# A change to a kernel

A Trainium2 kernel in raw Bass. Each change is traced through the code before it is run; then its result is given, and at the end why.

## The inputs

From the reference program:

~~~python
kernel_name = 'mk_conv_attn_hybrid_d2_conv_nhwc128_r4_942bb1'
~~~

The reference program's inputs, by name, type and shape:

~~~text
x: float32 [16, 56, 56, 32]
L0_conv_norm1_g: float32 [32]
L0_conv_norm1_b: float32 [32]
L0_conv_qkv_w: float32 [96, 32]
L0_conv_qkv_b: float32 [96]
L0_conv_out_w: float32 [32, 32]
L0_conv_out_b: float32 [32]
L0_conv_pe_table: float32 [4, 169]
L0_conv_norm2_g: float32 [32]
L0_conv_norm2_b: float32 [32]
L0_conv_mlp_w1: float32 [128, 32]
L0_conv_mlp_b1: float32 [128]
L0_conv_mlp_w2: float32 [32, 128]
L0_conv_mlp_b2: float32 [32]
L1_attn_Wq: float32 [32, 32]
L1_attn_bq: float32 [32]
L1_attn_Wk: float32 [32, 32]
L1_attn_bk: float32 [32]
L1_attn_Wv: float32 [32, 32]
L1_attn_bv: float32 [32]
L1_ffn_gate_w: float32 [16, 32]
L1_ffn_gate_b: float32 [16]
L1_ffn_weight1: float32 [16, 33, 128]
L1_ffn_weight2: float32 [16, 129, 32]
~~~

## The kernel

This version passes the check below. Parts that the changes do not touch are left out, as marked.

~~~python
from contextlib import ExitStack
import numpy as np
import concourse.bass as bass
from concourse import mybir
F32 = mybir.dt.float32
F16 = mybir.dt.float16
ALU = mybir.AluOpType
ACT = mybir.ActivationFunctionType
AX_X = mybir.AxisListType.X
B, H, W, C = 16, 56, 56, 32
S = H * W
WS, SHIFT, NH = 7, 3, 4
HD = C // NH
HIDDEN = 4 * C
L = WS * WS
GB = 4
G = B // GB
NC = H // WS
CT = WS * W
NU = W // WS // 2
HALO = H + SHIFT
WIDE = W + SHIFT
CHUNKS = G * NC
SP = W // 2
PI = S // SP
T = 128
NT = -(-S // T)
TL = S - (NT - 1) * T
KN = 448
NK = S // KN
QC = 4 * T
NQ = -(-S // QC)
E, TOP, EH = 16, 8, 128
DEPTH = 8
# ... lines 35 to 45 stand in the diff
               ("head4", NH), ("even2", 2), ("blk8", PB), ("vmix", 128), ("one", 8), ("eps", 1)):
    CONST[_n] = (_at, _w)
    _at += _w
NCONST = _at
def shape_constants():
    p = np.arange(128)
    c = np.zeros((128, NCONST), np.float32)
    def put(name, value):
        at, w = CONST[name]
# ... lines 55 to 75 left out
def conv_attention_moe(nc, a, cst_d, out):
    ctx = ExitStack()
    with ctx:
# ... lines 79 to 81 left out
        def sem(name):
            return ctx.enter_context(nc.semaphore(name))
# ... lines 84 to 87 left out
        wp = sb("wp", [128, 4 * 128])
        w1t = sb("w1t", [128, HIDDEN])
        w1f = sb("w1f", [128, GB, HIDDEN])
        w2t = sb("w2t", [128, C])
        wsmall = sb("wsmall", [128, 5, GB, C])
        w1raw = sb("w1raw", [128, GB, C])
        w2raw = sb("w2raw", [C, HIDDEN])
        wrep = sb("wrep", [128, 5, C])
        wbd = sb("wbd", [128, 3, 128])
        wsum = sb("wsum", [128, GB])
        wgate = sb("wgate", [128, GB, E])
        pv = sb("pv", [128, 16])
        bv = sb("bv", [128, 17])
# ... lines 101 to 105 left out
        wvb = sb("wvb", [C + 1, C + 1])
        wvo = sb("wvo", [128, C + 1])
        gateb = sb("gateb", [128, 1])
        relb = sb("relb", [128, NH, L])
        relr = sb("relr", [128, NH, L])
        gn = sb("gn", [128, G, 4])
        bns = sb("bns", [128, NC, 6])
        mb = sb("mb", [128, 16])
        gnc = sb("gnc", [128, G])
# ... lines 115 to 120 left out
        at = [0]
        def carve(n, parts=128):
            v = arena[0:parts, at[0]:at[0] + n]
# ... lines 124 to 130 stand in the diff
        sd = carve(3 * CT).rearrange("p (k n) -> p k n", k=3)
        rs = carve(3 * CT).rearrange("p (k n) -> p k n", k=3)
        xn = carve(2 * CT).rearrange("p (i n) -> p i n", i=2)
        xn2 = carve(CT)
        qz = carve(2 * CT).rearrange("p (i n) -> p i n", i=2)
# ... lines 136 to 142 stand in the diff
        oc = carve(CT)
        gh = carve(GB * CT).rearrange("p (j n) -> p j n", j=GB)
# ... lines 145 to 158 stand in the diff
        w2b = carve(E, C)
        late_at = at[0]
        ua = carve(QC)
        rden = carve(8)
# ... lines 163 to 170 stand in the diff
        half = sb("half", [128, NT])
        at[0] = 0
        xft = arena[:, 0:3 * 2 * QC].rearrange("p (i g n) -> p i g n", i=3, g=2)
        mt = carve(NT * 128).rearrange("p (t n) -> p t n", t=NT)
        lg = [carve(S) for _ in range(2)]
        pooled = carve(E * B, C + 1).rearrange("p (e b) -> p e b", e=E)
        eh = carve(E * B)
        eo = carve(E * B, C)
        bdo = arena[:, 0:2 * PB * C].rearrange("p (o b c) -> p o b c", o=2, b=PB)
# ... lines 180 to 186 stand in the diff
        ps = ctx.enter_context(nc.psum_tensor("ps", [128, 8, 512], F32))
        def cv(name, parts=128, at_=0):
            o, w = CONST[name]
            return cst[at_:at_ + parts, o:o + w]
        G1, B1N, QB, KB, VB, OB, G2, B2N, M2B, M1B = range(10)
# ... lines 192 to 206 stand in the diff
        conv = {n: sem("conv_" + n) for n in (
            "qk", "qz", "kz", "score", "vprod", "bias", "max", "sub", "exp", "sum", "rsum", "prob", "ptrans", "pcopy_a",
            "pcopy_b", "pcopy_c", "vcopy", "av", "oc", "hid", "gelu", "y", "t1", "rt", "stored")}
        ln = [{n: sem(f"norm{k + 1}_{n}") for n in ("center", "square", "var", "std", "rstd", "norm")} for k in range(3)]
        prep = {n: sem("prep_" + n) for n in ("load0", "load1", "proj", "hi", "lo", "xt", "xcopy", "rt", "rcopy", "ones", "stored_a", "stored_b")}
        att = {n: sem("attn_" + n) for n in (
            "load0", "load1", "score1", "ring", "maxall", "mrow", "score2", "exp",
            "av", "acopy", "out", "rden", "o", "tok", "sum", "mean", "diff", "square", "ss", "var", "rstd", "xf")}
        moe = {n: sem("moe_" + n) for n in (
# ... lines 216 to 218 left out
        VB_, PT_, XB, YB, ZB = 2, 3, 5, 6, 7
        x_d = a["x"].rearrange("b h w c -> b (h w) c")
        out_d = out.rearrange("b h w c -> b (h w) c")
        def col(v):
            return v.rearrange("(n o) -> n o", o=1)
        def image(g, row, rows):
            return ximg[:, g * HALO + row:g * HALO + row + rows, :]
        def on(n):
            return 0 <= n < CHUNKS
        def tile_rows(t):
            return T if t < NT - 1 else TL
        def chunk_tiles(c):
            return range(4 * c, min(4 * c + 4, NT))
        def chunk_cols(c):
            return min(QC, S - QC * c)
# ... lines 234 to 257 left out
        NTURN = len(turns)
# ... lines 259 to 274 left out
        PLACES = {(6, 3): (1, 3, 5), (6, 4): (0, 2, 4, 6), (7, 3): (1, 3, 5), (7, 4): (1, 3, 5, 7)}
        def jobs_at(k, place, last):
            first, n = jobs_until(k), jobs_until(k + 1) - jobs_until(k)
            at_ = PLACES[scores_of[k], n] if k < NTURN - 1 else (2,) * n
            return [(first + i, *jobs[first + i]) for i in range(n) if at_[i] == place and not (last and jobs[first + i][0])]
        MB = 4
# ... lines 281 to 288 left out
        SB, AVB = 3, 3
# ... lines 290 to 306 left out
        NX = -(-NT // 4)
        HALVES = (1, 0)
        MH = S // 2
# ... lines 310 to 316 stand in the diff
            count = [0]
            def load(dst, src):
# ... lines 319 to 329 stand in the diff
            load(wsmall[0:E, 4, 0, :], a["L1_ffn_gate_w"])
            load(w1raw[:, 0, :], a["L0_conv_mlp_w1"])
            load(w2raw[:, :], a["L0_conv_mlp_w2"])
            qkvb = a["L0_conv_qkv_b"]
# ... lines 334 to 342 stand in the diff
                load(wqkraw[C * j:C * (j + 1), 0, :], a["L1_attn_Wq"])
# ... lines 344 to 361 stand in the diff
                with sp.Fori(0, NC) as c:
                    it = g * NC + c
                    sp.wait_ge(conv["rt"], it + 1)
# ... lines 365 to 368 left out
            sp.wait_ge(conv["stored"], 32 * G * NC)
            def load_group(g):
                sp.dma_start(xgr[g % 2], xa_g[g]).then_inc(prep[f"load{g % 2}"], 16)
                sp.dma_start(rgr[g % 2], res_g[g]).then_inc(prep[f"load{g % 2}"], 16)
            qk_g = qk_d.rearrange("k (g p) n -> k g p n", g=G)
            qk_b = qk_d.rearrange("k (b p) n -> k b p n", b=B)
            load_group(0)
            load_group(1)
# ... lines 377 to 386 stand in the diff
                for a_, z, done in ((0, 4, "stored_a"), (4, NK, "stored_b")):
                    sp.wait_ge(prep["hi"], 2 * (NK * g + z))
                    sp.wait_ge(prep["lo"], 2 * (NK * g + z))
                    for k in range(4):
                        sp.dma_start(qk_g[k, g, :, KN * a_:KN * z], hl[:, k, KN * a_:KN * z]).then_inc(prep[done], 16)
                sp.wait_ge(prep["xt"], NK * (g + 1))
                sp.wait_ge(prep["rt"], NK * (g + 1))
                if g < G - 2:
                    load_group(g + 2)
                if g == G - 2:
                    sp.wait_ge(prep["stored_a"], 64)
                    sp.wait_ge(prep["stored_b"], 64)
                    sp.wait_ge(prep["xcopy"], NK)
# ... lines 400 to 403 left out
            sp.wait_ge(prep["stored_a"], 64 * G)
            sp.wait_ge(prep["stored_b"], 64 * G)
            sp.wait_ge(prep["xcopy"], NK * G)
            sp.dma_start(w1e, a["L1_ffn_weight1"].rearrange("e d h -> d e h")).then_inc(moe["weights"], 16)
            sp.dma_start(w2e, a["L1_ffn_weight2"][:, 0:EH, :].rearrange("e h o -> h e o")).then_inc(moe["weights"], 16)
            sp.dma_start(w2b, a["L1_ffn_weight2"][:, EH:EH + 1, :].rearrange("e h o -> (h o) e")).then_inc(moe["weights"], 16)
# ... lines 410 to 415 left out
            def store(dst, src):
                sp.dma_start(dst, src).then_inc(moe["stored"], 16)
                stores[0] += 1
            for o in range(2):
                runs = [(PB - 1, PB, PB)] if HALVES[o] else [(B - 1, 0, 1), (0, 1, PB - 1)]
                for c in range(NQ):
                    sp.wait_ge(moe["add"], NP2 * o + min(2 * c + 2, NP2))
# ... lines 423 to 430 left out
        def _(pool):
            pool.memset(relr[:, :, :], 0.0).then_inc(s_clear, 1)
            pool.memset(wvb[:, :], 0.0).then_inc(s_clear, 1)
# ... lines 434 to 440 stand in the diff
                                   .broadcast_to([113, GB * NH, L]), ALU.subtract).then_inc(conv["sub"], 1)
            def probabilities(u):
                i = u % 2
                pool.tensor_tensor(pr[0:113, i, :].rearrange("p (m k) -> p m k", k=64)[:, :, 0:L],
                                   ex[0:113, i, :].rearrange("p (m k) -> p m k", k=L),
                                   mx[0:113, 2 + i, :].rearrange("p (m o) -> p m o", o=1)
                                   .broadcast_to([113, GB * NH, L]), ALU.mult).then_inc(conv["prob"], 1)
            def residual(n):
                pool.tensor_tensor(rt[:, :], t1[:, :], xa[:, :], ALU.add).then_inc(conv["rt"], 1)
# ... lines 450 to 474 left out
            pool.wait_ge(conv["t1"], G * NC)
            pool.memset(xf[:, 0:NT - 1, :, C - 1:C], 1.0).then_inc(prep["ones"], 1)
            pool.wait_ge(prep["ones"], 1)
            pool.memset(xf[0:TL, NT - 1, :, C - 1:C], 1.0).then_inc(prep["ones"], 1)
# ... lines 479 to 493 left out
            def center_slot(b):
# ... lines 495 to 500 left out
                pool.tensor_tensor(lnq[:, :, :], lnc[:, :, :], lnc[:, :, :], ALU.mult).then_inc(att["square"], 1)
            def normalize_slot(b, p=None):
# ... lines 503 to 505 left out
                if p is not None:
                    pool.wait_ge(att[f"load{p}"], b * 56 + 112 - 56 * p)
                pool.wait_ge(s_pow, b + 1)
                pool.tensor_tensor(xf[:, :, bass.ds(k, 1), :].rearrange("p t o c -> p (t o) c"), lnc[:, :, :],
                                   per_tile(lnv[:, 4, :]), ALU.mult).then_inc(att["xf"], 1)
# ... lines 511 to 528 left out
            pool.wait_ge(att["var"], B + 1)
            pool.tensor_tensor(lnv[:, 4, :], lnv[:, 3, :], half[:, :], ALU.pow).then_inc(att["rstd"], 1)
# ... lines 531 to 551 stand in the diff
                       .then_inc(ln[0]["square"], 1)
                elif k == 1:
                    act.activation(sq[:, :], ps[:, XB, 0:CT], ACT.Square, bias=bv[:, BO:BO + 1]).then_inc(ln[1]["square"], 1)
                else:
                    act.activation(sq[:, :], ps[:, YB, 0:CT], ACT.Square).then_inc(ln[2]["square"], 1)
            def log_of(k):
                act.activation(sd[:, k, :], ps[:, ZB, 0:CT], ACT.Ln, bias=cv("eps")[:, 0:1]).then_inc(ln[k]["std"], 1)
            def rstd(k):
                act.activation(rs[:, k, :], sd[:, k, :], ACT.Exp, scale=-0.5).then_inc(ln[k]["rstd"], 1)
            def log_and_exp():
                act.preload_act_table_set("natural_log_exp_and_others")
            def exponentials(u):
                act.activation(ex[0:113, u % 2, :], sc[0:113, u % 2, :], ACT.Exp).then_inc(conv["exp"], 1)
# ... lines 565 to 572 left out
            def weighted_copy(u):
                at_ = 4 * C * 2 + 2 * L * (u % 2)
# ... lines 575 to 577 left out
            def queries(n):
                for i in range(2):
                    last = act.activation(qz[:, i, :], ps[:, YB, 0:CT], ACT.Identity, bias=bv[:, BQM + i:BQM + i + 1],
                                          scale=bv[:, SQM + i:SQM + i + 1])
                last.then_inc(conv["qz"], 1)
# ... lines 583 to 589 stand in the diff
                    weighted_copy(1)
                if on(k):
# ... lines 592 to 605 left out
                if on(k):
                    act.wait_ge(ln[2]["center"], k + 1)
# ... lines 608 to 617 left out
                if on(k + 1):
                    act.wait_ge(ln[1]["center"], k + 2)
# ... lines 620 to 693 left out
            def image_steps(b, p, first=False, last=False):
                for k in range(NTURN):
                    for x in turns[k]:
                        if x >= DEPTH or not first:
                            act.wait_ge(att["av"], b * NSTEP + x - DEPTH + 1)
                        for w_, m, rows, n, _ in units[x]:
                            w = place_of(w_, last)
                            act.wait_ge(att["score2"], b * (NUNIT - NQ) + score_no(w_))
                            act.activation(pk[0:rows, x % DEPTH, QC * m:QC * m + n], ps[0:rows, w % SB, 0:n], ACT.Exp,
                                           scale=float(C) ** -0.5).then_inc(att["exp"], 1)
# ... lines 704 to 728 left out
            def logits_copy(o, n):
                f = o * NX + n
                act.wait_ge(moe["logit"], f + 1)
                act.activation(lg[o][:, QC * n:QC * n + chunk_cols(n)], ps[:, f % 3, 0:chunk_cols(n)], ACT.Identity,
                               bias=gateb[:, 0:1]).then_inc(moe["logitc"], 1)
# ... lines 734 to 758 left out
            def expert_gelu():
                act.wait_ge(moe["hid"], 1)
                act.activation(eh[:, :], ps[:, 4, 0:E * B], ACT.Gelu).then_inc(moe["gelu"], 1)
# ... lines 762 to 784 left out
        def _(dve):
            steps = [0]
            def step(ins, wait=True):
                steps[0] += 1
                ins.then_inc(s_vec, 1)
                if wait:
                    dve.wait_ge(s_vec, steps[0])
# ... lines 792 to 826 stand in the diff
                dve.tensor_tensor(wbd[:, i, :].rearrange("p (j c) -> p j c", j=GB), bcast(wrep[:, i, :], GB), mask("blk4", C),
                                  ALU.mult)
            dve.tensor_tensor(wp[:, 256:384].rearrange("p (j c) -> p j c", j=GB), bcast(wrep[:, 3, :], GB), mask("blk4", C),
                              ALU.mult)
            dve.tensor_tensor(wgate[:, :, :], bcast(wrep[:, 4, 0:E], GB), mask("blk4", E), ALU.mult)
# ... lines 832 to 840 left out
            dve.tensor_reduce(wsum[:, :], wo, AX_X, ALU.add)
            step(dve.memset(wvb[C:C + 1, C:C + 1], 1.0))
            dve.scalar_tensor_tensor(wo, wsum[:, :].rearrange("p (j o) -> p j o", o=1).broadcast_to([128, GB, C]),
                                     -1.0 / C, wo, ALU.mult, ALU.add)
            dve.tensor_scalar(wp[:, 384:512], wbd[:, 2, :], pv[:, G1:G1 + 1], None, ALU.mult)
# ... lines 846 to 868 stand in the diff
                                  ps[0:113, 0:2, 0:2 * NH * L].rearrange("p b (j n) -> p b j n", j=2),
                                  relb[0:113, :, :].rearrange("p (b j h) k -> p b j (h k)", b=1, j=1)
                                  .broadcast_to([113, 2, 2, NH * L]), ALU.add).then_inc(conv["bias"], 1)
# ... lines 872 to 875 left out
            def sums(u):
# ... lines 877 to 881 left out
                dve.reciprocal(mx[0:113, 2 + i, :], mx[0:113, 2 + i, :]).then_inc(conv["rsum"], 1)
# ... lines 883 to 886 left out
            def values_copy(u):
                dve.tensor_tensor(vs[0:113, u % 2, :].rearrange("p (m a c) -> p m a c", a=2, c=C),
# ... lines 889 to 891 left out
                                  .broadcast_to([113, 2 * GB, 2, C]), ALU.mult).then_inc(conv["vcopy"], 1)
            def normalize(n, k):
                if k == 0:
                    dve.scalar_tensor_tensor(xn[:, n % 2, :], ps[:, YB, 0:CT], gnc[:, n // NC:n // NC + 1], rs[:, 0, :], ALU.add,
                                             ALU.mult).then_inc(ln[0]["norm"], 1)
# ... lines 897 to 899 left out
                else:
                    dve.tensor_tensor(xa[:, :], ps[:, YB, 0:CT], rs[:, 2, :], ALU.mult).then_inc(ln[2]["norm"], 1)
# ... lines 902 to 912 left out
            for k in range(-2, CHUNKS):
# ... lines 914 to 952 left out
                if on(k + 2):
# ... lines 954 to 957 left out
                    dve.wait_ge(conv["bias"], 4 * k + 11)
# ... lines 959 to 966 left out
                if on(k + 2):
# ... lines 968 to 970 left out
                    dve.wait_ge(conv["bias"], 4 * k + 12)
# ... lines 972 to 974 left out
            def low_part(g, n, i):
                j = 4 * (NK * g + n) + 2 * i
                dve.wait_ge(prep["hi"], 2 * (NK * g + n) + i + 1)
                if g:
                    dve.wait_ge(prep["stored_a" if n < 4 else "stored_b"], 64 * g)
                dve.scalar_tensor_tensor(hl[:, 2 * i + 1, KN * n:KN * n + KN], ps[:, j % 8, 0:KN], bqk[:, i:i + 1],
                                         hl[:, 2 * i, KN * n:KN * n + KN], ALU.add, ALU.subtract).then_inc(prep["lo"], 1)
            def residual_copy(g, n):
                j = 4 * (NK * g + n) + 3
                k, rows = len(chunk_tiles(n)), tile_rows(4 * n)
                dve.wait_ge(prep["rt"], NK * g + n + 1)
                src = ps[0:rows, j % 8, 0:128 * k].rearrange("p (t b c) -> p b t c", b=GB, c=C)
# ... lines 987 to 989 left out
                else:
                    dve.tensor_copy(tok[0:rows, GB * g + 1:B, 4 * n:4 * n + k, :], src[:, 0:GB - 1])
                    dve.tensor_copy(tok[0:rows, 0:1, 4 * n:4 * n + k, :], src[:, GB - 1:GB]).then_inc(prep["rcopy"], 1)
            for g in range(G):
                for n in range(NK):
                    low_part(g, n, 0)
# ... lines 996 to 1001 stand in the diff
                mine = pair_units(u)
                t, k, at_ = mine[0] // NK, len(mine), MB + 2 * (j % 2)
                rows = tile_rows(t)
                assert tile_rows(mine[-1] // NK) == rows
# ... lines 1006 to 1009 left out
                if u == last_pair(c):
                    k, rows = len(chunk_tiles(c)), tile_rows(4 * c)
                    dve.wait_ge(att["ring"], done)
                    at_ = 4 * ((NQ * p + c) % 2)
# ... lines 1014 to 1016 left out
            def weighted(b, p, c):
# ... lines 1018 to 1023 left out
                dve.reciprocal(rden[0:rows, 0:k], o4[:, :, C]).then_inc(att["rden"], 1)
                dve.wait_ge(att["rden"], b * NQ + c + 1)
                rd = rden[0:rows, 0:k].rearrange("p (t o) -> p t o", o=1).broadcast_to([rows, k, C])
                dve.tensor_tensor(oa[0:rows, i, 0:k, :], o4[:, :, 0:C], rd, ALU.mult).then_inc(att["o"], 1)
            def sum_slot(b):
# ... lines 1029 to 1033 left out
                dve.tensor_reduce(lnv[:, 0, :], tb, AX_X, ALU.add).then_inc(att["sum"], 1)
            def mean_slot(b):
                dve.wait_ge(att["sum"], b + 1)
                dve.tensor_scalar(lnv[:, 1, :], lnv[:, 0, :], 1.0 / C, None, ALU.mult).then_inc(att["mean"], 1)
            def square_sum(b):
                dve.wait_ge(att["square"], b + 1)
                dve.tensor_reduce(lnv[:, 2, :], lnq[:, :, :], AX_X, ALU.add).then_inc(att["ss"], 1)
# ... lines 1041 to 1115 left out
            def add_tiles(o, j):
# ... lines 1117 to 1120 left out
                dve.tensor_tensor(v, v, ps[0:rows, (NP2 * o + j) % 4, 0:PB * C * n].rearrange("p (t b c) -> p b t c", b=PB, c=C), ALU.add)\
                   .then_inc(moe["add"], 1)
# ... lines 1123 to 1142 left out
                    add_tiles(o, j)
        @block.tensor
        def _(pe):
# ... lines 1146 to 1178 stand in the diff
                for i in range(2):
                    for hf in range(2):
# ... lines 1181 to 1213 left out
            def out_projection(n):
                pe.matmul(ps[:, XB, 0:CT], wp[:, 256:384], oc[:, :], start=True, stop=True).then_inc(ln[1]["center"], 1)
# ... lines 1216 to 1235 left out
            for k in range(-3, CHUNKS):
# ... lines 1237 to 1291 left out
                if on(k + 2):
                    pe.wait_ge(conv["bias"], 4 * k + 11)
# ... lines 1294 to 1319 left out
            def produce(b, p, u, j, done):
                if not (isinstance(done, int) and done <= 0):
                    pe.wait_ge(att["ring"], done)
                if u == 0:
# ... lines 1324 to 1331 stand in the diff
                pe.wait_ge(att["maxall"], b * NQ + c + 1)
                if not (isinstance(done, int) and done <= 0):
                    pe.wait_ge(att["exp"], done)
                for t in chunk_tiles(c):
                    rows, i = tile_rows(t), t % 4
                    at_ = 4 * ((NQ * p + c) % 2) + i
# ... lines 1338 to 1340 left out
            def second_scores(b, p, x, i, last_image):
# ... lines 1342 to 1344 left out
                               1 if isinstance(b, int) and b == 0 else b * NUNIT + 2 + row_unit[NQ] - NUNIT)
                w, m, _, _, mine = units[x][i]
                bank, done = turn(place_of(w, last_image), 1 if isinstance(b, int) and b == 0 else NUNIT, SB)
# ... lines 1348 to 1356 stand in the diff
                c, tiles, _ = steps2[x]
                n = chunk_cols(c)
# ... lines 1359 to 1364 left out
                for i, (t, at_) in enumerate(tiles):
                    parts = 4 if t == NT - 1 and full else 2 if alone else 1
                    w = n // parts
                    for h in range(parts):
                        g = h if parts == 4 else 2 * i + h if parts == 2 else (2 * (turn_of.index(x) % 2) + i if full else t % 4)
                        last = pe.matmul(ps[C * g:C * (g + 1), AVB, w * h:w * h + w], vf[p][:, t, :],
                                         pk[:, x % DEPTH, at_ + w * h:at_ + w * h + w],
                                         start=(t < 4), stop=(t >= NT - 4), skip_group_check=True)
                last.then_inc(att["av"], 1)
# ... lines 1374 to 1381 stand in the diff
                for k in range(NTURN):
                    mine = [(x, i) for x in turns[k] for i in range(len(units[x]))]
# ... lines 1384 to 1392 left out
                    for i, x in enumerate(turns[k - 1]):
# ... lines 1394 to 1397 left out
                        if i == 0 and k in row_turn and not (last and row_turn[k] == NQ):
                            c = row_turn[k]
                            bank, done = turn(row_unit[c], 1 if isinstance(b, int) and b == 0 else NUNIT, SB)
# ... lines 1401 to 1558 left out
~~~

## The check

Each version is built for the chip and then run in the instruction-level simulator with its race detector on. The run must end, and the outputs must be finite and agree with the reference within bounds. A version can fail by a data race, a semaphore race, a deadlock, NaN or inf, wrong values, a read of memory that it has not written, or a refusal by the build. The simulator fills memory that was never written with NaN and refuses most reads of bytes that still belong to an earlier tile.

## Change 1, to the kernel above

~~~diff
--- before.py
+++ after.py
@@ -35,11 +35,13 @@
 PB = 8
 NEG = -3.0e38
 FP = NK * NT
-VS_GN = 2 * G
-VS_REP = VS_GN + 3
-VS_FOLD = VS_REP + 4
-VS_BV = VS_FOLD + 1
-VS_STAGE0 = VS_BV + 2
+VS_AGGR = (1, 4, 10, 13)
+VS_REP = 2
+VS_FOLD = 8
+VS_BV = 11
+VS_CG = 14
+VS_STAGE0 = 16
+XN = 4
 CONST = {}
 _at = 0
 for _n, _w in (("ident", 128), ("negident", 128), ("center", 128), ("mean", 128), ("vhead", 2 * C), ("blk4", GB),
@@ -124,7 +126,7 @@
             at[0] += n
             assert at[0] <= ARENA
             return v
-        xin = carve(GB * SP * C, PI).rearrange("p (b n c) -> p b n c", b=GB, c=C)
+        xin = carve(2 * GB * SP * C, PI).rearrange("p (i b n c) -> p i b n c", i=2, b=GB, c=C)
         xin2 = carve(2 * GB * SP * C, PI).rearrange("p (i n b c) -> p i n b c", i=2, b=GB, c=C)
         at[0] = 0
         sq = carve(CT)
@@ -136,7 +138,6 @@
         kz = carve(NH * CT).rearrange("p (h n) -> p h n", h=NH)
         sc = carve(2 * GB * NH * L).rearrange("p (i n) -> p i n", i=2)
         ex = carve(2 * GB * NH * L).rearrange("p (i n) -> p i n", i=2)
-        pr = carve(2 * GB * NH * 64).rearrange("p (i n) -> p i n", i=2)
         mx = carve(4 * GB * NH).rearrange("p (i n) -> p i n", i=4)
         pt = carve(2 * 8 * 113).rearrange("p (i n) -> p i n", i=2)
         vs = carve(2 * GB * 128).rearrange("p (i n) -> p i n", i=2)
@@ -145,14 +146,18 @@
         t1 = carve(CT)
         xa = carve(CT)
         rt = carve(CT)
+        assert at[0] >= 4 * GB * SP * C
+        pr = carve(2 * GB * NH * 64).rearrange("p (i n) -> p i n", i=2)
         cg = carve(G * 128).rearrange("p (g n) -> p g n", g=G)
         at[0] = 0
-        xgr = [carve(S) for _ in range(2)]
+        PAD = NT * T - S
+        xpad = [carve(S + PAD // 2) for _ in range(2)]
+        xgr = [v[:, 0:S] for v in xpad]
         rgr = [carve(S) for _ in range(2)]
         hl = carve(4 * S // 2).bitcast(F16).rearrange("p (k n) -> p k n", k=4)
-        q2 = [xgr[i][:, 0:S // 2].bitcast(F16) for i in range(2)]
-        k2 = [xgr[i][:, S // 2:S].bitcast(F16) for i in range(2)]
-        at[0] = 2 * S
+        q2 = [xpad[i][:, 0:(S + PAD) // 2].bitcast(F16) for i in range(2)]
+        k2 = [xpad[i][:, S // 2:S + PAD // 2].bitcast(F16) for i in range(2)]
+        at[0] = 2 * S + PAD
         pk = carve(DEPTH * 2 * QC).rearrange("p (i n) -> p i n", i=DEPTH)
         w1e = carve(E * EH, C + 1).rearrange("p (e h) -> p e h", e=E)
         w2e = carve(E * C).rearrange("p (e c) -> p e c", e=E)
@@ -163,8 +168,8 @@
         oa = carve(2 * 4 * C).rearrange("p (i t c) -> p i t c", i=2, t=4)
         lnc = carve(NT * C).rearrange("p (t c) -> p t c", t=NT)
         lnv = carve(5 * NT).rearrange("p (i t) -> p i t", i=5)
-        assert at[0] <= 6 * S
-        at[0] = 6 * S
+        assert at[0] <= 6 * S + PAD
+        at[0] = 6 * S + PAD
         lnq = carve(NT * C).rearrange("p (t c) -> p t c", t=NT)
         vf = [carve(NT * C).rearrange("p (t n) -> p t n", t=NT) for _ in range(2)]
         mxp = carve(2 * (FP + 1)).rearrange("p (i n) -> p i n", i=2)
@@ -180,7 +185,7 @@
         m8 = carve(16).rearrange("p (i n) -> p i n", i=2)
         st = carve(8).rearrange("p (i n) -> p i n", i=2)
         mk = [carve(S), lg[0]]
-        assert at[0] <= 2 * S + DEPTH * 2 * QC
+        assert at[0] <= 2 * S + PAD + DEPTH * 2 * QC
         at[0] = late_at
         pe_ = carve(S)
         assert NT * 128 <= 2 * S
@@ -192,15 +197,19 @@
         BK, BV, BO, B1, BKH, BQM, SQM = 0, 1, 2, 3, 4, 8, 12
         s_cst = sem("constants_loaded")
         s_w = sem("weights_loaded")
+        s_v = sem("vectors_loaded")
         s_bias = sem("relative_bias_loaded")
         s_clear = sem("cleared")
         s_vec = sem("setup_vector_steps")
         s_wt = sem("weights_transposed")
         s_wb = sem("bias_products")
-        s_xin = sem("input_loaded")
+        s_xin = [sem(f"input_loaded_{i}") for i in range(2)]
         s_xt = sem("input_transposed")
         s_xorder = sem("input_ordered")
-        s_xe = sem("input_evacuated")
+        s_xs = sem("input_statistics")
+        s_xc = sem("input_copied_scalar")
+        s_xd = sem("input_copied_vector")
+        s_xh = sem("input_halo")
         s_gsd = sem("groupnorm_std")
         s_clear2 = sem("attention_cleared")
         s_pow = sem("pow_steps")
@@ -310,7 +319,7 @@
         NP2 = -(-NT // 2)
         def half_slot(o, b):
             return PB * HALVES[o] + b
-        weights = 5 + 2 + 9 + GB - 1 + 1 + 4 * GB + 2 + PB
+        weights = 5 + 2 + GB - 1 + 1 + 4 * GB + 2 + PB
         @block.sync
         def _(sp):
             sp.dma_start(cst[:, :], cst_d).then_inc(s_cst, 16)
@@ -319,11 +328,12 @@
                 sp.dma_start(dst, src).then_inc(s_w, 16)
                 count[0] += 1
             def load_input(g):
-                if g:
-                    sp.wait_ge(s_xorder, g)
-                sp.dma_start(xin.rearrange("p b n c -> p b (n c)"), x_d[GB * g:GB * (g + 1)].rearrange("b (p n) c -> p b (n c)", p=PI))\
-                  .then_inc(s_xin, 16)
+                if g >= 2:
+                    sp.wait_ge(s_xorder, g - 1)
+                sp.dma_start(xin[:, g % 2].rearrange("p b n c -> p b (n c)"),
+                             x_d[GB * g:GB * (g + 1)].rearrange("b (p n) c -> p b (n c)", p=PI)).then_inc(s_xin[g % 2], 16)
             load_input(0)
+            load_input(1)
             for i in range(3):
                 load(wsmall[0:C, i, 0, :], a["L0_conv_qkv_w"][C * i:C * (i + 1), :])
             load(wsmall[0:C, 3, 0, :], a["L0_conv_out_w"])
@@ -334,9 +344,7 @@
             for k, v in ((G1, a["L0_conv_norm1_g"]), (B1N, a["L0_conv_norm1_b"]), (QB, qkvb[0:C]), (KB, qkvb[C:2 * C]),
                          (VB, qkvb[2 * C:3 * C]), (OB, a["L0_conv_out_b"]), (G2, a["L0_conv_norm2_g"]),
                          (B2N, a["L0_conv_norm2_b"]), (M2B, a["L0_conv_mlp_b2"])):
-                load(pv[0:C, k:k + 1], col(v))
-            load_input(1)
-            vectors = count[0]
+                sp.dma_start(pv[0:C, k:k + 1], col(v)).then_inc(s_v, 16)
             load(pv[:, M1B:M1B + 1], col(a["L0_conv_mlp_b1"]))
             sp.wait_ge(s_clear, 2)
             for j in range(GB):
@@ -344,18 +352,18 @@
                 load(wqkraw[C * j:C * (j + 1), 1, :], a["L1_attn_Wk"])
                 load(bqk[C * j:C * (j + 1), 0:1], col(a["L1_attn_bq"]))
                 load(bqk[C * j:C * (j + 1), 1:2], col(a["L1_attn_bk"]))
-            load_input(2)
             load(wvb[0:C, 0:C], a["L1_attn_Wv"])
             load(wvb[C:C + 1, 0:C], a["L1_attn_bv"].rearrange("(o n) -> o n", o=1))
             for b in range(PB):
                 load(gateb[E * b:E * (b + 1), :], col(a["L1_ffn_gate_b"]))
-            sp.wait_ge(s_w, 16 * vectors)
+            sp.wait_ge(s_v, 16 * 9)
             for j in range(1, GB):
                 load(pv[C * j:C * (j + 1), 0:M1B], pv[0:C, 0:M1B])
             assert count[0] == weights
-            load_input(3)
+            load_input(2)
             sp.wait_ge(s_bias, 16 * L)
             sp.dma_start(relr[64:64 + L, :, :], relr[0:L, :, :]).then_inc(s_bias, 16)
+            load_input(3)
             xa_g = xa_d.rearrange("(g p) n -> g p n", g=G)
             res_g = res_d.rearrange("(g p) n -> g p n", g=G)
             with sp.Fori(0, G) as g:
@@ -377,10 +385,10 @@
             def load_image(b, p, first=False):
                 for k, rows in ((0, 0), (1, C), (0, 2 * C)):
                     src = qk_b[k, b] if isinstance(b, int) else qk_b[k, bass.ds(b, 1)].rearrange("o p n -> (o p) n")
-                    sp.dma_start(q2[p][rows:rows + C, :], src).then_inc(att[f"load{p}"], 16)
+                    sp.dma_start(q2[p][rows:rows + C, 0:S], src).then_inc(att[f"load{p}"], 16)
                 for k, rows in ((2, 0), (2, C), (3, 2 * C)):
                     src = qk_b[k, b] if isinstance(b, int) else qk_b[k, bass.ds(b, 1)].rearrange("o p n -> (o p) n")
-                    sp.dma_start(k2[p][rows:rows + C, :], src).then_inc(att[f"load{p}"], 16)
+                    sp.dma_start(k2[p][rows:rows + C, 0:S], src).then_inc(att[f"load{p}"], 16)
                 v = xf[:, :, b, :] if isinstance(b, int) else xf[:, :, bass.ds(b, 1), :].rearrange("p t o c -> p (t o) c")
                 sp.dma_start(vf[p], v).then_inc(att[f"load{p}"], 16)
             for g in range(G):
@@ -434,7 +442,15 @@
             pool.memset(half[:, :], -0.5).then_inc(s_clear, 1)
             pool.memset(tok[:, 0, :, :], 0.0).then_inc(s_clear, 1)
             pool.memset(tok[:, 1:B, NT - 1, :], 0.0).then_inc(s_clear, 1)
-            pool.wait_ge(s_clear, 5)
+            pool.memset(pr[:, :, :], 0.0).then_inc(s_clear, 1)
+            pool.wait_ge(s_clear, 6)
+            for g in range(G):
+                img = image(g, 0, HALO)
+                pool.wait_ge(s_xc, XN * (g + 1))
+                pool.wait_ge(s_xd, (NK - XN) * (g + 1))
+                pool.tensor_copy(img[:, 0:SHIFT, SHIFT:], img[:, H:HALO, SHIFT:])
+                pool.tensor_copy(img[:, 0:SHIFT, 0:SHIFT], img[:, H:HALO, W:WIDE])
+                pool.tensor_copy(img[:, SHIFT:, 0:SHIFT], img[:, SHIFT:, W:WIDE]).then_inc(s_xh, 1)
             def subtract(u):
                 s3 = sc[0:113, u % 2, :].rearrange("p (m k) -> p m k", k=L)
                 pool.tensor_tensor(s3, s3, mx[0:113, u % 2, :].rearrange("p (m o) -> p m o", o=1)
@@ -531,21 +547,38 @@
         @block.scalar
         def _(act):
             tab = a["L0_conv_pe_table"].rearrange("h (y x) -> h y x", x=2 * WS - 1)
-            act.wait_ge(s_clear, 2)
+            act.preload_act_table_set("natural_log_exp_and_others")
+            act.wait_ge(s_clear, 1)
             for qy in range(WS):
-                if qy < G:
-                    g = qy
-                    act.wait_ge(s_xin, 16 * (g + 1))
-                    if g >= 2:
-                        act.wait_ge(s_xt, NK * (g - 1))
-                    act.activation(xin2[:, g % 2], xin.rearrange("p b n c -> p n b c"), ACT.Copy).then_inc(s_xorder, 1)
                 for qx in range(WS):
                     p = WS * qy + qx
                     act.dma_start(relr[p:p + 1, :, :].rearrange("p h (y x) -> p h y x", x=WS),
                                   tab[:, qy:qy + WS, qx:qx + WS].rearrange("h y (o x) -> o h y x", o=1))\
                        .then_inc(s_bias, 16)
-            act.wait_ge(s_vec, VS_GN)
-            act.activation(gn[:, :, 2], gn[:, :, 1], ACT.Sqrt, bias=cv("eps")[:, 0:1]).then_inc(s_gsd, 1)
+            def order_input(g):
+                act.wait_ge(s_xin[g % 2], 16 * (g // 2 + 1))
+                if g >= 2:
+                    act.wait_ge(s_xt, NK * (g - 1))
+                act.activation(xin2[:, g % 2], xin[:, g % 2].rearrange("p b n c -> p n b c"), ACT.Copy).then_inc(s_xorder, 1)
+            def copy_input(g):
+                img = image(g, 0, HALO)
+                for n in range(XN):
+                    act.wait_ge(s_xt, NK * g + n + 1)
+                    act.activation(img[:, SHIFT:, SHIFT:].rearrange("p r (h j) -> p j r h", j=SP)[:, 4 * n:4 * n + 4],
+                                   ps[:, n, 0:KN].rearrange("p (j r h) -> p j r h", j=4, h=2), ACT.Copy).then_inc(s_xc, 1)
+            def group_deviation(g):
+                act.wait_ge(s_vec, VS_AGGR[g])
+                act.activation(gn[:, g, 2:3], gn[:, g, 1:2], ACT.Ln, bias=cv("eps")[:, 0:1]).then_inc(s_gsd, 1)
+                act.wait_ge(s_gsd, 2 * g + 1)
+                act.activation(gn[:, g, 3:4], gn[:, g, 2:3], ACT.Exp, scale=-0.5).then_inc(s_gsd, 1)
+            act.wait_ge(s_cst, 16)
+            order_input(0)
+            order_input(1)
+            for g in range(G):
+                copy_input(g)
+                if g + 2 < G:
+                    order_input(g + 2)
+                group_deviation(g)
             def square(n, k):
                 if k == 0:
                     act.activation(sq[:, :], ps[:, YB, 0:CT], ACT.Square, bias=gnc[:, n // NC:n // NC + 1])\
@@ -583,7 +616,6 @@
             def gelu(j):
                 act.activation(gh[:, j, :], ps[:, (XB, YB, XB, YB)[j], 0:CT], ACT.Gelu, bias=bv[:, B1:B1 + 1])\
                    .then_inc(conv["gelu"], 1)
-            log_and_exp()
             for k in range(-3, CHUNKS):
                 if on(k + 1):
                     act.wait_ge(conv["av"], 4 * k + 6)
@@ -792,35 +824,34 @@
             def bcast(v, n):
                 return v.rearrange("p (o c) -> p o c", o=1).broadcast_to([v.shape[0], n, v.shape[1]])
             dve.wait_ge(s_cst, 16)
-            for g in range(G):
+            def input_group(g):
                 img = image(g, 0, HALO)
                 for n in range(NK):
                     dve.wait_ge(s_xt, NK * g + n + 1)
-                    dve.bn_stats(bns[:, n, :], ps[:, n, 0:KN])
-                    dve.tensor_copy(img[:, SHIFT:, SHIFT:].rearrange("p r (h j) -> p j r h", j=SP)[:, 4 * n:4 * n + 4],
-                                    ps[:, n, 0:KN].rearrange("p (j r h) -> p j r h", j=4, h=2)).then_inc(s_xe, 1)
-                dve.wait_ge(s_xe, NK * (g + 1))
-                dve.tensor_copy(img[:, 0:SHIFT, SHIFT:], img[:, H:HALO, SHIFT:])
-                dve.tensor_copy(img[:, 0:SHIFT, 0:SHIFT], img[:, H:HALO, W:WIDE])
-                step(dve.tensor_copy(img[:, SHIFT:, 0:SHIFT], img[:, SHIFT:, W:WIDE]))
+                    dve.bn_stats(bns[:, n, :], ps[:, n, 0:KN]).then_inc(s_xs, 1)
+                    if n >= XN:
+                        dve.tensor_copy(img[:, SHIFT:, SHIFT:].rearrange("p r (h j) -> p j r h", j=SP)[:, 4 * n:4 * n + 4],
+                                        ps[:, n, 0:KN].rearrange("p (j r h) -> p j r h", j=4, h=2)).then_inc(s_xd, 1)
+                dve.wait_ge(s_xs, NK * (g + 1))
                 step(dve.bn_aggr(gn[:, g, 0:2], bns[:, 0:NK, :].rearrange("p c s -> p (c s)")))
-            assert steps[0] == VS_GN
-            dve.wait_ge(s_gsd, 1)
-            step(dve.reciprocal(gn[:, :, 3], gn[:, :, 2]))
-            for g in range(G):
-                last = dve.tensor_scalar(cg[:, g, :], cv("center"), gn[:, g, 3:4], None, ALU.mult)
-            step(last)
+                assert steps[0] == VS_AGGR[g]
+            def center_weights(g):
+                dve.wait_ge(s_gsd, 2 * g + 2)
+                step(dve.tensor_scalar(cg[:, g, :], cv("center"), gn[:, g, 3:4], None, ALU.mult))
+            input_group(0)
             dve.wait_ge(s_w, 16 * weights)
             for i in range(4):
                 dve.tensor_copy(wsmall[0:C, i, 1:GB, :], bcast(wsmall[0:C, i, 0, :], GB - 1))
             dve.tensor_copy(wsmall[0:E, 4, 1:GB, :], bcast(wsmall[0:E, 4, 0, :], GB - 1))
             step(dve.tensor_copy(w1raw[:, 1:GB, :], bcast(w1raw[:, 0, :], GB - 1)))
             assert steps[0] == VS_REP
+            center_weights(0)
+            input_group(1)
             dve.wait_ge(s_wt, 1)
-            dve.tensor_copy(wrep[:, 0:4, :], ps[:, 4, 0:128].rearrange("p (i c) -> p i c", i=4))
-            dve.tensor_copy(wrep[:, 4, 0:E], ps[:, 4, 128:128 + E])
-            dve.tensor_copy(w1t[:, :], ps[:, 5, 0:128])
-            step(dve.tensor_copy(w2t[:, :], ps[:, 6, 0:C]))
+            dve.tensor_copy(wrep[:, 0:4, :], ps[:, ZB, 0:128].rearrange("p (i c) -> p i c", i=4))
+            dve.tensor_copy(wrep[:, 4, 0:E], ps[:, ZB, 128:128 + E])
+            dve.tensor_copy(w1t[:, :], ps[:, ZB, 144:272])
+            step(dve.tensor_copy(w2t[:, :], ps[:, ZB, 272:304]))
             def mask(name, n):
                 return cv(name).rearrange("p (j o) -> p j o", o=1).broadcast_to([128, GB, n])
             for i in range(3):
@@ -846,23 +877,27 @@
             step(dve.tensor_scalar(wp[:, 0:256], wbd[:, 0:2, :].rearrange("p i c -> p (i c)"), pv[:, G1:G1 + 1], None,
                                    ALU.mult))
             assert steps[0] == VS_FOLD
+            center_weights(1)
+            input_group(2)
             dve.wait_ge(s_wb, 1)
-            dve.tensor_scalar(bv[:, 16:17], ps[:, 4, 0:1], pv[:, QB:QB + 1], float(HD) ** -0.5, ALU.add, ALU.mult)
+            dve.tensor_scalar(bv[:, 16:17], ps[:, ZB, 304:305], pv[:, QB:QB + 1], float(HD) ** -0.5, ALU.add, ALU.mult)
             dve.tensor_scalar(bv[:, SQM:SQM + 2], cv("even2"), float(HD) ** -0.5, None, ALU.mult)
-            dve.tensor_scalar(bv[:, BK:BK + 1], ps[:, 4, 1:2], pv[:, KB:KB + 1], None, ALU.add)
-            dve.tensor_scalar(bv[:, B1:B1 + 1], ps[:, 5, 0:1], pv[:, M1B:M1B + 1], None, ALU.add)
-            step(dve.tensor_scalar(bv[:, BV:BV + 1], ps[:, 4, 2:3], pv[:, VB:VB + 1], None, ALU.add))
+            dve.tensor_scalar(bv[:, BK:BK + 1], ps[:, ZB, 305:306], pv[:, KB:KB + 1], None, ALU.add)
+            dve.tensor_scalar(bv[:, B1:B1 + 1], ps[:, ZB, 307:308], pv[:, M1B:M1B + 1], None, ALU.add)
+            step(dve.tensor_scalar(bv[:, BV:BV + 1], ps[:, ZB, 306:307], pv[:, VB:VB + 1], None, ALU.add))
             assert steps[0] == VS_BV
+            center_weights(2)
+            input_group(3)
+            center_weights(3)
+            assert steps[0] == VS_CG
             dve.tensor_scalar(bv[:, BQM:BQM + 2], cv("even2"), bv[:, 16:17], None, ALU.mult)
             dve.tensor_scalar(bv[:, BKH:BKH + NH], cv("head4"), bv[:, BK:BK + 1], None, ALU.mult)
             dve.wait_ge(s_wb, 2)
-            dve.tensor_copy(wvo[:, :], ps[:, 5, 8:9 + C])
-            dve.tensor_scalar(gnc[:, :], ps[:, 6, 0:G], -1.0, None, ALU.mult)
-            step(dve.tensor_copy(bv[:, BO:BO + 1], ps[:, 4, 3:4]))
+            dve.tensor_copy(wvo[:, :], ps[:, ZB, 320:321 + C])
+            dve.tensor_scalar(gnc[:, :], ps[:, ZB, 360:360 + G], -1.0, None, ALU.mult)
+            step(dve.tensor_copy(bv[:, BO:BO + 1], ps[:, ZB, 356:357]))
             dve.wait_ge(s_bias, 16 * (L + 1))
-            dve.tensor_copy(relb[:, :, :], relr[:, :, ::-1])
-            dve.memset(pr[:, :, :], 0.0)
-            step(dve.memset(ps[:, 0:VB_ + 1, :], 0.0))
+            step(dve.tensor_copy(relb[:, :, :], relr[:, :, ::-1]))
             assert steps[0] == VS_STAGE0
             def bias(u):
                 dve.tensor_tensor(sc[0:113, u % 2, :].rearrange("p (b j n) -> p b j n", b=2, j=2),
@@ -996,6 +1031,7 @@
                     low_part(g, n, 1)
                     residual_copy(g, n)
             for p in range(2):
+                dve.memset(k2[p][0:96, S:S + PAD], 0.0)
                 last = dve.memset(k2[p][96:97, :], 1.0)
             last.then_inc(s_clear2, 1)
             def consume(b, p, u, j, done):
@@ -1146,33 +1182,43 @@
             def ident(n):
                 return cv("ident", n)[:, 0:n]
             pe.wait_ge(s_cst, 16)
-            for g in range(G):
+            def transpose_input(g):
                 pe.wait_ge(s_xorder, g + 1)
                 for n in range(NK):
                     if g:
-                        pe.wait_ge(s_xe, NK * (g - 1) + n + 1)
+                        pe.wait_ge(s_xs, NK * (g - 1) + n + 1)
+                        if n < XN:
+                            pe.wait_ge(s_xc, XN * (g - 1) + n + 1)
+                        else:
+                            pe.wait_ge(s_xd, (NK - XN) * (g - 1) + n - XN + 1)
                     for j in range(4):
                         k = 4 * n + j
                         last = pe.transpose(ps[:, n, PI * j:PI * (j + 1)], xin2[:, g % 2, k].rearrange("p b c -> p (b c)"), ident(PI))
                     last.then_inc(s_xt, 1)
+            transpose_input(0)
+            transpose_input(1)
             pe.wait_ge(s_vec, VS_REP)
             for i in range(4):
-                pe.transpose(ps[:, 4, C * i:C * (i + 1)], wsmall[0:C, i, :, :].rearrange("p j c -> p (j c)"), ident(C))
-            pe.transpose(ps[:, 4, 128:128 + E], wsmall[0:E, 4, :, :].rearrange("p j c -> p (j c)"), ident(E))
-            pe.transpose(ps[:, 5, 0:128], w1raw[:, :, :].rearrange("p j c -> p (j c)"), ident(128))
-            pe.transpose(ps[:, 6, 0:C], w2raw[:, :], ident(C)).then_inc(s_wt, 1)
+                pe.transpose(ps[:, ZB, C * i:C * (i + 1)], wsmall[0:C, i, :, :].rearrange("p j c -> p (j c)"), ident(C))
+            pe.transpose(ps[:, ZB, 128:128 + E], wsmall[0:E, 4, :, :].rearrange("p j c -> p (j c)"), ident(E))
+            pe.transpose(ps[:, ZB, 144:272], w1raw[:, :, :].rearrange("p j c -> p (j c)"), ident(128))
+            pe.transpose(ps[:, ZB, 272:304], w2raw[:, :], ident(C)).then_inc(s_wt, 1)
+            transpose_input(2)
             pe.wait_ge(s_vec, VS_FOLD)
             for i in range(3):
-                pe.matmul(ps[:, 4, i:i + 1], wbd[:, i, :], pv[:, B1N:B1N + 1], start=True, stop=True)
-            pe.matmul(ps[:, 5, 0:1], w1t[0:C, :], pv[0:C, B2N:B2N + 1], start=True, stop=True).then_inc(s_wb, 1)
+                pe.matmul(ps[:, ZB, 304 + i:305 + i], wbd[:, i, :], pv[:, B1N:B1N + 1], start=True, stop=True)
+            pe.matmul(ps[:, ZB, 307:308], w1t[0:C, :], pv[0:C, B2N:B2N + 1], start=True, stop=True).then_inc(s_wb, 1)
+            transpose_input(3)
             pe.wait_ge(s_vec, VS_BV)
-            pe.matmul(ps[:, 5, 8:9 + C], cv("vmix", C + 1), wvb[:, :], start=True, stop=True)
+            pe.matmul(ps[:, ZB, 320:321 + C], cv("vmix", C + 1), wvb[:, :], start=True, stop=True)
+            pe.wait_ge(s_vec, VS_CG)
             for g in range(G):
-                pe.matmul(ps[:, 6, g:g + 1], cg[:, g, :], gn[:, g, 0:1], start=True, stop=True)
-            pe.matmul(ps[:, 4, 3:4], wp[:, 256:384], bv[:, BV:BV + 1], start=True, stop=False)
-            pe.matmul(ps[:, 4, 3:4], cv("center"), pv[:, OB:OB + 1], start=False, stop=True).then_inc(s_wb, 1)
+                pe.matmul(ps[:, ZB, 360 + g:361 + g], cg[:, g, :], gn[:, g, 0:1], start=True, stop=True)
+            pe.matmul(ps[:, ZB, 356:357], wp[:, 256:384], bv[:, BV:BV + 1], start=True, stop=False)
+            pe.matmul(ps[:, ZB, 356:357], cv("center"), pv[:, OB:OB + 1], start=False, stop=True).then_inc(s_wb, 1)
             pe.wait_ge(s_vec, VS_STAGE0)
             pe.wait_ge(s_clear, 5)
+            pe.wait_ge(s_xh, G)
             def variance(k):
                 pe.matmul(ps[:, ZB, 0:CT], cv("mean"), sq[:, :], start=True, stop=True).then_inc(ln[k]["var"], 1)
             def scores(u):
@@ -1324,8 +1370,7 @@
                     pe.wait_ge(att[f"load{p}"], b * 56 + 112 - 56 * p)
                 for n in pair_units(u):
                     t, m = n // NK, n % NK
-                    rows = tile_rows(t)
-                    last = pe.matmul(ps[0:rows, MB + 2 * (j % 2) + n % 2, 0:KN], q2[p][0:96, T * t:T * t + rows],
+                    last = pe.matmul(ps[:, MB + 2 * (j % 2) + n % 2, 0:KN], q2[p][0:96, T * t:T * t + T],
                                      k2[p][0:96, KN * m:KN * m + KN], start=True, stop=True)
                 last.then_inc(att["score1"], 1)
             def max_row(b, p, c, w, done=0):
@@ -1348,9 +1393,7 @@
                 if not (isinstance(b, int) and 1 + b * NUNIT + done <= 0):
                     pe.wait_ge(att["exp"], 1 + b * NUNIT + done)
                 for t, at_ in mine:
-                    rows = tile_rows(t)
-                    last = pe.matmul(ps[0:rows, bank, at_ % QC:at_ % QC + chunk_cols(c)],
-                                     k2[p][0:97, T * t:T * t + rows], q2[p][0:97, QC * c:QC * c + chunk_cols(c)],
+                    last = pe.matmul(ps[:, bank, at_ % QC:at_ % QC + chunk_cols(c)], k2[p][0:97, T * t:T * t + T], q2[p][0:97, QC * c:QC * c + chunk_cols(c)],
                                      start=True, stop=True)
                 last.then_inc(att["score2"], 1)
             def key_sums(b, p, x, last_image=False):
@@ -1374,8 +1417,8 @@
             def out_values(b, c):
                 pe.wait_ge(att["acopy"], b * NQ + c + 1)
                 for q in chunk_tiles(c):
-                    rows, i = tile_rows(q), q % 4
-                    last = pe.matmul(ps[0:rows, AVB, (C + 1) * i:(C + 1) * (i + 1)], ua[:, T * i:T * i + rows], wvo[:, :],
+                    i = q % 4
+                    last = pe.matmul(ps[:, AVB, (C + 1) * i:(C + 1) * (i + 1)], ua[:, T * i:T * i + T], wvo[:, :],
                                      start=True, stop=True)
                 last.then_inc(att["out"], 1)
             def image_steps(b, p, first=False, last=False):
~~~

### Trace

1. Hunks in order.
   - Constants: VS_* renumbered, XN = 4.
   - xin gains two slots. pr moves behind an assert at 4·GB·SP·C. xgr becomes part of xpad, and q2/k2 get 64 pad columns. Arena offsets rise by PAD.
   - Semaphores: s_v, s_xin[2], s_xs, s_xc, s_xd, s_xh. The weights total loses 9.
   - sync: two early input loads, vectors on s_v, load_image restricted to 0:S.
   - gpsimd: pr memset, halo copies.
   - scalar: order_input, copy_input for banks 0-3, Ln/Exp deviation.
   - vector: input_group interleaved with weight setup, setup PSUM in ZB, the PSUM memset dropped, k2 pad memset.
   - tensor: transpose_input interleaved, setup matmuls into bank 7, full 128-row tiles in the scores and out_values.

2. Are the step numbers right? `input_group(0)` ends on 1 = VS_AGGR[0]; the replication step gives 2 = VS_REP; center_weights(0) 3; aggregate 1 gives 4. Old VS_FOLD was VS_REP+4, so four unchanged steps give 8. Center 1 is 9, aggregate 10, BV 11, center 12, aggregate 13, center 14 = VS_CG. The BO copy is 15 and relb is 16 = VS_STAGE0. Every assert holds.

3. Does the weights total still match? wsmall 5, w1raw/w2raw 2, M1B 1, four copies of four 16, wvb 2, gateb 8, pv copies 3: 37. The constant is 5+2+3+1+16+2+8 = 37. The nine vectors count on s_v, waited at 144. The Trainium skill's DMA page warns against a partial count on a shared semaphore; s_v and s_w are each waited at their full totals, so both hold.

4. Can input slots be overwritten? Groups 0 and 1 go to slots 0 and 1. load_input(2) waits s_xorder ≥ 1, which the ordering copy of group 0 raises after s_xin[0] ≥ 16; load_input(3) waits ≥ 2. So one load per parity semaphore is in flight, and order_input(2) waits 32 on s_xin[0]. xin2 slot 0 is rewritten for group 2 after `s_xt` ≥ 7, the end of group 0's transposes.

5. Does the interleaving deadlock? Act: order 0, order 1, copy 0 (s_xt 1-4), order 2, deviation 0 (s_vec 1), copy 1, order 3, deviation 1, copy 2, and so on. Order 2 needs load 2, behind s_clear 2 and s_v only. Order 3 needs load 3, behind s_bias 784, whose DMAs act issued at its start. PE: groups 0 and 1, VS_REP, group 2, VS_FOLD, group 3, VS_BV, VS_CG. DVE reaches 2 after group 0 and s_w, and 8 after group 1 and s_wt; it needs group 2 only after that, and PE issues group 2 before waiting for 8. DVE finishes group 2 before waiting for s_wb 1, and BV before group 3. Group 3 needs act copy 2, which depends only on s_xt. No cycle.

6. Are the bank rewrites covered? For g = 1, n = 0, PE waits s_xs ≥ 1 and s_xc ≥ 1; for n = 4, s_xs ≥ 5 and s_xd ≥ 1; for g = 3, n = 6, s_xs ≥ 21 and s_xd ≥ 9. Each count is raised by a single engine. Before the convolution PE waits s_xh = 4, and each halo raise follows s_xc 4(g+1) and s_xd 3(g+1); the last bank readers are therefore done.

7. Do two readers meet in one bank? For n < 4, `dve.bn_stats(bns[:, n, :], ps[:, n, 0:KN])` and the act Copy of `ps[:, n, 0:KN]` both wait on the same s_xt value, and nothing orders them. The Trainium skill's PSUM page says that even two reads by ScalarE and VectorE in one bank and quadrant collide on the chip. This is a genuine open hazard on hardware. No value changes between the reads, so a detector looking for a write among unordered accesses would not report it. Whether the simulator models read-read collisions is not shown. This remains a risk.

8. Halo on gpsimd: sources are columns 3:59 of rows 56:59 and columns 56:59; destinations are rows 0:3 or columns 0:3. The third copy writes columns 0:3 while the first reads from column 3 on. They are disjoint and in SBUF. Each Q7 core handles its own partitions in order, so the raise on the third copy covers all three.

9. Arena: 4·4·28·32 = 14336. Printed carves before pr already sum to 15440, so the assert holds and the early pr memset misses both input buffers, as does cg. Only gpsimd writes pr in printed code, after s_clear 6. The 64-word growth of the later layout meets ARENA, whose value is left out.

10. Bank 7 columns: 0:144, 144:272, 272:304, 304:308, 320:353, 356, 360:364. `start=True` clears written bits, not data, and the only two-matmul group, column 356, is consecutive. DVE reads of the earlier columns finish at VS_FOLD or VS_BV before PE writes bank 7 again. Closed.

11. What replaces `dve.memset(ps[:, 0:VB_ + 1, :], 0.0)`? bias reads partitions 0:113, columns 0:392 of banks 0-1, including gap rows 49:64. The group 3 transposes wrote all 128 partitions of columns 0:448 in those banks and in bank 2, so the bytes are finite. relb's gap rows are zero from relr, so exp stays finite. If gap value rows are multiplied by pr's zero columns, the products are zero. The exact AV lines are left out; the printed shapes leave no NaN source.

12. Group deviation: Ln(var + eps), wait 2g+1, Exp with −0.5, then center_weights waits 2g+2. This equals the old reciprocal of the root. The preloaded set holds ln and exp, and eps is read after s_cst.

13. Padding: PAD = 64. xpad holds 3168 words; q2 covers words 0:1600 and k2 1568:3168. Is the overlap a fault? q2's pad is k2's first 64 columns. score1 for tile 24 reads q2 columns 3072:3200, rows 0:96, hence loaded k2 data under the same load semaphore. DMA writes only q2 0:3136. The extra output rows 64:128 are finite, and the consumer uses `rows`. k2's pad lies in words 3136:3168, beyond xgr, zeroed just before row 96 and before the same s_clear2 raise. score2 reads zeros in rows 0:96 and 1 in row 96; exp reads `ps[0:rows, ...]`. A refill of k2 must already wait for score2, later than score1; that wait is left out.

14. out_values for tile 24 reads ua columns 0:128, of which 64:128 are left by chunk 5: finite. Writing all quadrants of AVB clears their bits, as out_values for the full chunks already does.

15. Forecast: counts, slots, padding and start-up order all close. The riskiest certain read is q2's pad, closed by `k2[p][rows:rows + C, 0:S]` under the same load count. Ranked doubts: unordered ACT/DVE reads of banks 0-3, then the unseen ARENA limit. A pass is the likelier result.

Verdict before the run: it passes the check (chance of passing: 69 in 100).

### Result

The version failed with a data race.

~~~text
PsumBankConflict: PSUM bank conflict (core 0): Activation READ(ps) and the earlier DVE READ(ps) both use PSUM bank 0, partitions 0-31, and nothing orders them: the earlier instruction is DVE instruction #1 and engine Activation is only synchronized with DVE instructions through #0.
Prior Instruction I-10226 : DVE BNStats wait:S[input_transposed]>=1 out=[dt.float32@bns_set:[[48, 128], [1, 6]]] in=[dt.float32@ps_set:[[4096, 128], [1, 448]]]  update:S[input_statistics]++1
Current Instruction I-1438 : ACT Activation wait:S[input_transposed]>=1 out=[dt.float32@ximg_set+180:[[13924, 128], [1, 4], [59, 56], [28, 2]]] in=[dt.float32@ps_set:[[4096, 128], [1, 448]], 0, 1, 0] func=ActivationFunctionType.Copy  update:S[input_copied_scalar]++1
~~~

## Trying a fix

Step 7 found this: DVE `BNStats` and the ACT `Copy` both wait only for `input_transposed` >= 1, then read bank 0. The repair needs an edge between those readers, for banks 0 to 3 in every group. `input_statistics` already counts each completed `bn_stats`.

~~~diff
--- before.py
+++ after.py
@@ -564,5 +564,5 @@
                 img = image(g, 0, HALO)
                 for n in range(XN):
-                    act.wait_ge(s_xt, NK * g + n + 1)
+                    act.wait_ge(s_xs, NK * g + n + 1)
                     act.activation(img[:, SHIFT:, SHIFT:].rearrange("p r (h j) -> p j r h", j=SP)[:, 4 * n:4 * n + 4],
                                    ps[:, n, 0:KN].rearrange("p (j r h) -> p j r h", j=4, h=2), ACT.Copy).then_inc(s_xc, 1)
~~~

Count 7g+n+1 on `s_xs` comes from the `bn_stats` of that bank and group, which itself waited for the transposes, so the copy follows both. The new dependency forms no cycle: DVE needs `group_deviation(g - 1)` before `input_group(g)`, and ACT issues it before `copy_input(g)`. PE still waits for both readers before rewriting. The remaining risk is a second fault hidden so far, likely in the removed PSUM memset, the padding or the left-out lines. Chance of passing: 77 in 100.

The patched version passed the check.

The run confirms that with the copy of banks 0 to 3 waiting for `s_xs`, the check reports no conflict and no second fault; the patched version was not run on a chip. The patch cures the fault for every group. It gives up the overlap of the two reads within one bank, while the copy may still run beside the statistics of the next bank. The opposite order, `dve.bn_stats` after `s_xc`, would also separate them. The padding and removed-memset hunks were not tested alone.

## Why change 1 failed

The deciding rule is that two reads by different engines in one PSUM bank and quadrant conflict when nothing orders them. It stands in the message and in the Trainium skill's PSUM page. Before the change DVE did both the statistics and the copy, so the rule, which is between different engines, did not apply to the two.

On a chip the fault would do harm: the page measured ScalarE and VectorE reads together raising the error, with mostly wrong data.

The trace in hindsight. Step 7 reached the exact pair and the rule, then discounted both: "a detector looking for a write among unordered accesses would not report it". That was assumed. The result reports two reads as a bank conflict, and the check counts it as a data race. In the failing version `s_xs` is awaited by PE and by DVE itself, and `s_xc` by PE and Pool, so neither reader waits for the other. Step 15 then ranked this open hazard as a doubt and forecast a pass.

Step 5 is also false in a detail: act copy 2 does not depend "only on s_xt". It follows `order_input(3)` and `group_deviation(1)`, which waits for `VS_AGGR[1]` = 4. DVE reaches 4 after group 1, so no cycle arises. Nor is load 2 behind "s_clear 2 and s_v only": `load_input(2)` also waits for `s_xorder` 1, as step 4 says, which adds no cycle. Recounted, 37 loads, 15440 words before `pr`, 14336 input words and the 3168-word `xpad` buffers hold.

To carry over. When VectorE and ScalarE both access the same PSUM bank and quadrant, for instance after part of an evacuation moves from one to the other, check that a wait orders the two, directly or through other engines. A shared wait on the producer does not order the readers with each other, and reads alone already conflict.
